# A change to a kernel

A Trainium2 kernel in Tile for eight cores. Each change is traced through the code before it is run; then its result is given, and at the end why.

## The inputs

From the reference program:

~~~python
kernel_name = 'mk_conv_preact_d2_conv_nchw512_53fb84'
~~~

The reference program's inputs, by name, type and shape, before any split over the cores:

~~~text
x: bfloat16 [8, 512, 64, 64]
L0_conv_w_q: bfloat16 [512, 512]
L0_conv_w_off1: bfloat16 [64]
L0_conv_b_off1: bfloat16 [64]
L0_conv_w_off2: bfloat16 [2, 64]
L0_conv_w_kv: bfloat16 [1024, 512]
L0_conv_w_out: bfloat16 [512, 512]
L0_conv_b_out: bfloat16 [512]
L1_conv_conv_w: bfloat16 [32, 512]
L1_conv_conv_b: bfloat16 [32]
L1_conv_dw_w: bfloat16 [32, 1, 3, 3]
L1_conv_dw_b: bfloat16 [32]
L1_conv_fc1_w: bfloat16 [256, 1024]
L1_conv_fc1_b: bfloat16 [256]
L1_conv_fc2_w: bfloat16 [1024, 256]
L1_conv_fc2_b: bfloat16 [1024]
L1_conv_de_w: bfloat16 [32, 1, 3, 3]
L1_conv_de_b: bfloat16 [32]
L1_conv_out_w: bfloat16 [512, 32]
L1_conv_out_b: bfloat16 [512]
~~~

## The kernel

This version passes the check below. Parts that the changes do not touch are left out, as marked.

~~~python
import contextlib
import numpy as np
from concourse import mybir, bass
from concourse.libnrt import (
    PhysicalAddress,
    get_dma_mask_from_physical,
    logical_to_physical_core_id,
)
BF = mybir.dt.bfloat16
F32 = mybir.dt.float32
U32 = mybir.dt.uint32
ACT = mybir.ActivationFunctionType
OP = mybir.AluOpType
AX = mybir.AxisListType
POOL = mybir.EngineType.Pool
NC_ = 8
GROUPS = [list(range(8))]
def input_shard_spec():
    return {}
class Plan:
    caps = {"xc": 5, "S": 2, "P": 4, "Z": 1, "rz": 3, "O": 2, "att": 2, "W": 1, "fo": 4}
    hop = 0.2
    haste = 30.0
    comm = 6.5
    gate = {1: [("On", 2, 3)], 2: [("On", 4, 3), ("out", 0, 0)], 7: [("out", 4, 2)]}
    turn = {"Sp": 1, "Zp": 2, "Op": 2, "H2q": 3}
    def __init__(self, nb, step):
# ... lines 28 to 39 left out
        for n in reversed(self.topo()):
            o = self.ops[n]
            level[n] = o[1] + max(
                [level[c] + (0.0 if c[0] == n[0] else o[4] + self.hop) for c in self.succ[n]], default=o[4]
            )
        self.prio = {n: n[1] * step - level[n] - self.haste * (n[0][0] in "HT") for n in self.ops}
    def topo(self):
        nd = {n: len(o[2]) for n, o in self.ops.items()}
        out = [n for n, k in nd.items() if k == 0]
        for n in out:
            for c in self.succ[n]:
                nd[c] -= 1
                if nd[c] == 0:
                    out.append(c)
        return out
    def add(self, n, engine, length, deps, take=None, post=0.0, until=()):
        self.ops[n] = [engine, length, list(deps), take, post]
        if take:
            self.frees[take, n] = list(until)
    def sample(self, b, nb):
        def o(kind, *a):
            return (kind, b) + a
        add, R4 = self.add, range(4)
        add(o("X"), "SP", 0.6, [], "xc", 3.0, [o("T3e", t) for t in R4])
        for m in R4:
            for jt in range(2):
# ... lines 66 to 104 left out
    def order(self):
# ... lines 106 to 116 left out
        while len(out) < len(self.ops):
            best = None
            for n in ready:
                eng, _, _, take, _ = self.ops[n]
                t = max(engine[eng], earliest[n])
                if eng == "PE" and self.turn.get(n[0], 0) != tiling:
                    t += 0.1
                if take and len(rings[take]) >= self.caps[take]:
                    t0 = freed.get((take, rings[take][-self.caps[take]]))
                    if t0 is None:
                        continue
                    t = max(t, t0)
                if best is None or (t, self.prio[n]) < best[:2]:
                    best = (t, self.prio[n], n)
            t, _, n = best
# ... lines 132 to 139 left out
            for key in owner.get(n, ()):
                last[key] = max(last.get(key, 0.0), end + post + self.hop)
                left[key] -= 1
                if left[key] == 0:
                    freed[key] = last[key]
            for c in self.succ[n]:
                lat = 0.0 if c[0] == n[0] else post + (self.hop if self.ops[c][0] != eng else 0.13)
                earliest[c] = max(earliest[c], end + lat)
                nd[c] -= 1
                if nd[c] == 0:
                    ready.append(c)
        self.end = max(engine.values())
        return out
def kernel(tc, ins, outs):
    nc = tc.nc
    out = outs[0]
    oc_view = out.rearrange("b c h w -> b c (h w)")
    ins = {n: h[:] for n, h in ins.items()}
    x = ins["x"]
    pid = nc.partition_id()
    tabs = [nc.dram_tensor(f"tab{m}", [8192, 64], BF) for m in range(4)]
    ident_np = np.eye(128, dtype=np.float32)
    blk = np.kron(np.eye(8, dtype=np.float32), np.full((16, 16), 1.0 / 16.0, np.float32))
    ident_d = nc.inline_tensor(ident_np)
    blk_d = nc.inline_tensor(blk)
    jj = np.arange(256)
    basep = np.zeros((128, 2, 2), np.float32)
    for jt in range(2):
        for p in range(128):
            j = jt * 128 + p
            basep[p, jt, 0] = (j // 16) * 64.0 / 15.0 - 0.5
            basep[p, jt, 1] = (j % 16) * 64.0 / 15.0 - 0.5
    base_full = np.broadcast_to(basep[:, :, None, None, :], (128, 2, 4, 2, 2)).reshape(128, 32).copy()
    base_d = nc.inline_tensor(base_full)
    goff = np.zeros((128, 2, 4, 2), np.float32)
    goff[:, :, :, 1] = 1.0
    goff_d = nc.inline_tensor(goff.reshape(128, 16).copy())
    msk_np = np.ones((8, 128), np.float32)
    msk_np[7, :] = 0.0
    msk_d = nc.inline_tensor(msk_np)
    with (
        tc.sbuf_pool(name="cst", bufs=1) as cst,
        tc.psum_pool(name="ps", bufs=2) as ps,
        contextlib.ExitStack() as stack,
    ):
        pa = stack.enter_context(tc.sbuf_pool(name="pa", bufs=1))
        wrk = pa
        nc.scalar.preload_act_table_set("natural_log_exp_and_others")
        def psS():
            return ps.tile([128, 1024], F32, name="S", tag="S")
        def psO():
            return ps.tile([128, 512], F32, name="O", tag="O")
        def psZ():
            return ps.tile([128, 512], F32, name="Z", tag="Z", bufs=1)
        def psW():
            return ps.tile([128, 512], F32, name="W", tag="W", bufs=1)
        ident_f = pa.tile([128, 128], F32, name="ident_f")
        nc.scalar.dma_start(out=ident_f[:], in_=ident_d[:])
        blk_f = cst.tile([128, 128], F32, name="blk_f")
        nc.scalar.dma_start(out=blk_f[:], in_=blk_d[:])
        xf = cst.tile([128, 4, 4096], BF, name="xf")
        xs = x[bass.ds(pid, 1)].rearrange("b (k p) h w -> p (b k) (h w)", p=128)
        wq_n = pa.tile([128, 4, 512], BF, name="wq_n")
        for k in range(4):
            for h in range(2):
                nc.sync.dma_start(out=xf[:, k, h * 2048 : h * 2048 + 2048], in_=xs[:, k, h * 2048 : h * 2048 + 2048])
        nc.sync.dma_start(out=wq_n[:], in_=ins["L0_conv_w_q"].rearrange("(t p) c -> p t c", p=128))
        woff1 = pa.tile([128, 1], F32, name="woff1")
        boff1 = pa.tile([128, 1], F32, name="boff1")
        w2b = pa.tile([128, 4], F32, name="w2b")
# ... lines 210 to 219 left out
        base_t = pa.tile([128, 32], F32, name="base_t")
        nc.sync.dma_start(out=base_t[:], in_=base_d[:])
        goff_t = pa.tile([128, 16], F32, name="goff_t")
        nc.sync.dma_start(out=goff_t[:], in_=goff_d[:])
        wkv_n = pa.tile([128, 8, 512], BF, name="wkv_n")
        nc.sync.dma_start(out=wkv_n[:], in_=ins["L0_conv_w_kv"].rearrange("(t p) c -> p t c", p=128))
        wo_n = pa.tile([128, 4, 512], BF, name="wo_n")
        nc.sync.dma_start(out=wo_n[:], in_=ins["L0_conv_w_out"].rearrange("(t p) c -> p t c", p=128))
        convw_n = pa.tile([32, 512], BF, name="convw_n")
        nc.sync.dma_start(out=convw_n[:], in_=ins["L1_conv_conv_w"])
        outw_n = pa.tile([128, 4, 32], BF, name="outw_n")
# ... lines 231 to 233 left out
        f1_n = pa.tile([128, 2, 160], BF, name="f1_n")
# ... lines 235 to 237 left out
        f2a_n = pa.tile([128, 256], BF, name="f2a_n")
        f2b_n = pa.tile([32, 256], BF, name="f2b_n")
        nc.sync.dma_start(out=f2a_n[:], in_=ins["L1_conv_fc2_w"][bass.ds(n0, 128), :])
        nc.sync.dma_start(out=f2b_n[:], in_=ins["L1_conv_fc2_w"][bass.ds(n1, 32), :])
        mask = cst.tile([128, 1], F32, name="mask")
        nc.sync.dma_start(out=mask[:], in_=msk_d[bass.ds(pid, 1), :].rearrange("o p -> p o"))
        f2brow = cst.tile([128, 160], BF, name="f2brow")
# ... lines 245 to 247 left out
        dwb = cst.tile([32, 1], F32, name="dwb")
        nc.gpsimd.dma_start(out=dwb[:], in_=ins["L1_conv_dw_b"].unsqueeze(1))
        dww = pa.tile([128, 9], BF, name="dww")
# ... lines 251 to 254 left out
        dew = pa.tile([128, 9], BF, name="dew")
        outb = cst.tile([128, 4], F32, name="outb")
        bout = cst.tile([128, 4], F32, name="bout")
        f1b = cst.tile([128, 2], F32, name="f1b")
        convb = cst.tile([32, 1], F32, name="convb")
        deb = cst.tile([32, 1], BF, name="deb")
# ... lines 261 to 269 left out
        ident = cst.tile([128, 128], BF, name="ident")
        nc.vector.tensor_copy(ident[:], ident_f[:])
        blk2_f = cst.tile([128, 128], F32, name="blk2_f")
        nc.vector.tensor_scalar(blk2_f[:], blk_f[:], 1.0 / 4096.0, None, op0=OP.mult)
        ones = cst.tile([128, 64], BF, name="ones")
        nc.gpsimd.memset(ones[:], 1.0)
        wkvT = pa.tile([128, 4, 1024], BF, name="wkvT")
        woT = cst.tile([128, 4, 512], BF, name="woT")
        flip = [0]
        def evac(dst, src):
            flip[0] ^= 1
            if flip[0]:
                nc.vector.tensor_copy(dst, src)
            else:
                nc.scalar.copy(dst, src)
        def transpose_weight(dst, src, t0):
            pt = ps.tile([128, 2048], BF, name="TS", tag="S")
            for k in range(4):
                for t in range(4):
                    nc.tensor.transpose(
                        pt[:, k * 512 + t * 128 : k * 512 + t * 128 + 128],
                        src[:, t0 + t, k * 128 : k * 128 + 128],
                        ident[:],
                    )
            for k in (0, 2):
                (nc.scalar.copy if k else nc.vector.tensor_copy)(
                    dst[:, k : k + 2, t0 * 128 : t0 * 128 + 512],
                    pt[:, k * 512 : k * 512 + 1024].rearrange("p (k o) -> p k o", k=2),
                )
# ... lines 299 to 302 left out
        wqp = ps.tile([128, 2048], BF, name="TS", tag="S")
# ... lines 304 to 308 left out
        NB = 5
        st_b = pa.tile([128, 4, NB, 6], F32, name="st_b")
        mv = cst.tile([128, 4, 2], F32, name="mv")
        sa = cst.tile([128, 4], F32, name="sa")
        sq = cst.tile([128, 4], F32, name="sq")
        ND = NB * 512
        for k in range(4):
            for s in range(NB):
                nc.vector.bn_stats(st_b[:, k, s, :], xf[:, k, s * 512 : s * 512 + 512])
            junk = pa.tile([128, 4096 - ND], BF, name="junk", bufs=1)
            nc.scalar.activation(junk[:], xf[:, k, ND:], ACT.Copy, accum_out=sa[:, k : k + 1])
            junk2 = pa.tile([128, 4096 - ND], BF, name="junk2", tag="junk", bufs=1)
            nc.scalar.activation(junk2[:], xf[:, k, ND:], ACT.Square, accum_out=sq[:, k : k + 1])
            nc.vector.bn_aggr(mv[:, k, :], st_b[:, k].rearrange("p s d -> p (s d)"))
        me = cst.tile([128, 2, 4], F32, name="me")
        tmp4 = cst.tile([128, 4], F32, name="tmp4")
# ... lines 325 to 331 left out
        def group_norm(me_ap, ab, eps, wrk):
            pg = psW()
            nc.tensor.matmul(pg[:, 0:8], lhsT=blk_f[:], rhs=me_ap, start=True, stop=True)
            gs = wrk.tile([128, 2, 4], F32, name="gs")
            nc.vector.tensor_copy(gs[:].rearrange("p a b -> p (a b)"), pg[:, 0:8])
            t1 = wrk.tile([128, 4], F32, name="t1")
            nc.vector.tensor_tensor(t1[:], gs[:, 0, :], gs[:, 0, :], op=OP.mult)
            nc.vector.scalar_tensor_tensor(t1[:], gs[:, 1, :], eps, t1[:], op0=OP.add, op1=OP.subtract)
            nc.scalar.activation(t1[:], t1[:], ACT.Ln)
            nc.scalar.activation(ab[:, 0, :], t1[:], ACT.Exp, scale=-0.5)
            nc.vector.scalar_tensor_tensor(ab[:, 1, :], gs[:, 0, :], -1.0, ab[:, 0, :], op0=OP.mult, op1=OP.mult)
            return gs
        ab1 = cst.tile([128, 2, 4], F32, name="ab1")
        cwT = cst.tile([128, 4, 32], BF, name="cwT")
        cb = cst.tile([128, 4], F32, name="cb")
        owp = cst.tile([128, 4, 512], BF, name="owp")
        f1a = cst.tile([128, 256], BF, name="f1a")
        f1e = cst.tile([32, 256], BF, name="f1e")
        f2T = cst.tile([128, 2, 160], BF, name="f2T")
        tap = pa.tile([128, 4], F32, name="tap")
# ... lines 352 to 364 left out
        diag = cst.tile([128, 9, 32], BF, name="diag")
# ... lines 366 to 372 left out
        cws = [cst.tile([128, 4, 64], BF, name=f"cws{i}") for i in range(2)]
        for i in range(2):
            nc.gpsimd.memset(cws[i][:], 0.0)
        ybz = [cst.tile([128, 1], F32, name=f"ybz{i}") for i in range(2)]
        for i in range(2):
            nc.gpsimd.memset(ybz[i][:], 0.0)
        ypad = [cst.tile([128, 10, 66], BF, name=f"ypad{i}") for i in range(2)]
        ystk = [cst.tile([128, 4, 32], BF, name=f"ystk{i}") for i in range(2)]
        for i in range(2):
            nc.gpsimd.memset(ypad[i][:], 0.0)
            nc.gpsimd.memset(ystk[i][:], 0.0)
        def prep_rest():
            pt = ps.tile([128, 512], BF, name="T", tag="W", bufs=1)
            for k in range(4):
                nc.tensor.transpose(pt[:, k * 32 : k * 32 + 32], convw_n[:, k * 128 : k * 128 + 128], ident[0:32, 0:32])
            nc.vector.tensor_copy(cwT[:].rearrange("p a b -> p (a b)"), pt[:, 0:128])
            ow_rep = pa.tile([128, 4, 4, 32], BF, name="ow_rep")
            nc.vector.tensor_copy(ow_rep[:], outw_n[:].unsqueeze(2).broadcast_to([128, 4, 4, 32]))
            pt = ps.tile([128, 512], BF, name="T", tag="W", bufs=1)
            for t in range(4):
                nc.tensor.transpose(pt[:, t * 128 : t * 128 + 128], ow_rep[:, t].rearrange("p s c -> p (s c)"), ident[:])
            ow4 = pa.tile([128, 512], BF, name="ow4")
            nc.vector.tensor_copy(ow4[:], pt[:])
            pb = psW()
            for t in range(4):
                nc.tensor.matmul(
                    pb[:, t : t + 1], lhsT=ow4[0:32, t * 128 : t * 128 + 128], rhs=deb[:], start=True, stop=True
                )
            nc.vector.tensor_tensor(cb[:], pb[:, 0:4], outb[:], op=OP.add)
            for ph in range(4):
                nc.vector.tensor_scalar(owp[:, ph, :], ow4[:], tap[:, ph : ph + 1], None, op0=OP.mult)
            pt = ps.tile([128, 512], BF, name="T", tag="W", bufs=1)
            for t in range(2):
                nc.tensor.transpose(pt[:, t * 128 : t * 128 + 128], f1_n[:, t, 0:128], ident[:])
                nc.tensor.transpose(pt[0:32, 256 + t * 128 : 256 + t * 128 + 128], f1_n[:, t, 128:160], ident[:])
            nc.vector.tensor_copy(f1a[:], pt[:, 0:256])
            nc.vector.tensor_scalar(f1e[:], pt[0:32, 256:512], mask[0:32, :], None, op0=OP.mult)
            pt = ps.tile([128, 512], BF, name="T", tag="W", bufs=1)
            for t in range(2):
                nc.tensor.transpose(pt[:, t * 160 : t * 160 + 128], f2a_n[:, t * 128 : t * 128 + 128], ident[:])
                nc.tensor.transpose(
                    pt[:, t * 160 + 128 : t * 160 + 160], f2b_n[:, t * 128 : t * 128 + 128], ident[0:32, 0:32]
                )
            ptv = pt[:, 0:320].rearrange("p (t n) -> p t n", t=2)
            nc.vector.tensor_copy(f2T[:, :, 0:128], ptv[:, :, 0:128])
            nc.vector.tensor_scalar(f2T[:, :, 128:160], ptv[:, :, 128:160], mask[:], None, op0=OP.mult)
            nc.vector.tensor_scalar(f2brow[:, 128:160], f2brow[:, 128:160], mask[:], None, op0=OP.mult)
        kvT = pa.tile([128, 2, 512], BF, name="kvT")
        kvf = pa.tile([128, 4, 256], BF, name="kvf")
        qall = cst.tile([128, 4, 8, 512], BF, name="qall")
        qcs = [qall[:, m] for m in range(4)]
        qts, gats = {}, {}
        def q_table(m, tbs, first=False):
            if 0 in tbs:
                qts[m] = pa.tile([128, 32, 128], BF, name="qt", bufs=4)
            qt = qts[m]
            tv = tabs[m][:].rearrange("(p t g) c -> p (t g c)", p=128, g=2)
            for tb in tbs:
                pS = psS()
                for t in range(8):
                    tt = tb * 8 + t
                    for k in range(4):
                        nc.tensor.matmul(
                            pS[:, t * 128 : t * 128 + 128],
                            lhsT=xf[:, k, tt::32],
                            rhs=wqs[:, k, m * 128 : m * 128 + 128],
                            start=(k == 0),
                            stop=(k == 3),
                        )
                if first:
                    pbr = psZ()
                    for m in range(4):
                        nc.tensor.matmul(
                            pbr[:, m * 128 : m * 128 + 128],
                            lhsT=bqr[:, m : m + 1].broadcast_to([128, 128]),
                            rhs=ident_f[:],
                            start=True,
                            stop=True,
                        )
                    nc.vector.tensor_copy(brep[:], pbr[:])
                nc.vector.tensor_tensor(
                    qt[:, tb * 8 : tb * 8 + 8, :],
                    pS[:].rearrange("p (t c) -> p t c", t=8),
                    brep[:, m * 128 : m * 128 + 128].unsqueeze(1).broadcast_to([128, 8, 128]),
                    op=OP.add,
                )
                if tb % 2 or tb > 1:
                    lo, hi = (0 if tb == 1 else tb * 1024), tb * 1024 + 1024
                    nc.sync.dma_start(out=tv[:, lo:hi], in_=qt[:].rearrange("p t c -> p (t c)")[:, lo:hi])
        def q_gather(m):
            gat = pa.tile([128, 2, 2, 2, 3, 64], BF, name="gat", bufs=2)
            for jt in range(2):
                for g in range(2):
                    for r in range(2):
                        q = ((jt * 4 + m) * 2 + g) * 2 + r
                        nc.gpsimd.indirect_dma_start(
                            gat[:, jt, g, r].rearrange("p a c -> p (a c)"),
                            None,
                            tabs[m][:],
                            bass.IndirectOffsetOnAxis(ap=idx[:, q : q + 1], axis=0),
                        )
            gats[m] = gat
        def q_sum(m, jts=(0, 1)):
            gat = gats[m]
            for jt in jts:
                q0 = (jt * 4 + m) * 2
                wv = wc[:, q0 : q0 + 2].rearrange("p g r c -> p (g r) c").unsqueeze(3).broadcast_to([128, 4, 2, 64])
                pr = pa.tile([128, 2, 4, 64], BF, name="pr", bufs=2)
                nc.vector.tensor_tensor(
                    pr[:].rearrange("p g (r a) c -> p (g r) a c", a=2),
                    gat[:, jt, :, :, 0:3:2, :].rearrange("p g r a c -> p (g r) a c"),
                    wv,
                    op=OP.mult,
                )
                h2 = pa.tile([128, 2, 2, 64], BF, name="h2", bufs=2)
                nc.vector.tensor_tensor(h2[:], pr[:, :, 0:2, :], pr[:, :, 2:4, :], op=OP.add)
                nc.vector.tensor_tensor(
                    kvT[:, jt, m * 128 : m * 128 + 128].rearrange("p (g c) -> p g c", g=2),
# ... lines 491 to 494 left out
        def q_feats(m):
            pt = ps.tile([128, 512], BF, name="T", tag="W", bufs=1)
            for jt in range(2):
                nc.tensor.transpose(
                    pt[:, jt * 128 : jt * 128 + 128], kvT[:, jt, m * 128 : m * 128 + 128], ident[:]
                )
            nc.vector.tensor_copy(kvf[:, m, :], pt[:, 0:256])
        qss = {}
        def q_turn(m, half):
            if half == 0:
                qss[m] = pa.tile([128, 8, 512], BF, name="qs", bufs=4)
            qv = qss[m][:].rearrange("c r (p t) -> c t (r p)", t=32)
            pt = ps.tile([128, 2048], BF, name="TS", tag="S")
            for tt in range(16):
                nc.tensor.transpose(pt[:, tt * 128 : tt * 128 + 128], qts[m][:, half * 16 + tt, :], ident[:])
            cp = nc.vector.tensor_copy if m == 1 or (m, half) == (3, 0) else nc.scalar.copy
            for tb in range(2 * half, 2 * half + 2):
                cp(
                    qv[:, tb * 8 : tb * 8 + 8, :],
                    pt[:, (tb % 2) * 1024 : (tb % 2) * 1024 + 1024].rearrange("c (t p) -> c t p", t=8),
                )
        def q_send(m, cc):
            cc.remote_dma_broadcast_einops(qcs[m], qss[m][:], remote_sem=cc.sems[m], rearrange="R P S F -> S P R F")
        kv_mine = cst.tile([128, 4, 512], BF, name="kv_mine")
        pkv = {}
        def kv_part(m):
            if m == 0:
                pkv["v"] = psS()
            pv = pkv["v"]
            if m == 2 or m == 3:
                pk = psS()
                ks = (0, 1, 2) if m == 2 else (3,)
            for jt in range(2):
                nc.tensor.matmul(
                    pv[:, jt * 512 : jt * 512 + 512],
                    lhsT=kvf[:, m, jt * 128 : jt * 128 + 128],
                    rhs=wkvT[:, m, 512:1024],
                    start=(m == 0),
                    stop=(m == 3),
                )
            if m == 3:
                nc.scalar.copy(
                    kv_mine[:, :, 256:512].rearrange("p m (t c) -> p t m c", t=2),
                    pv[:].rearrange("p (t m c) -> p t m c", t=2, m=4),
                )
            if m < 2:
                return
            for ot in range(4):
                for k in ks:
                    nc.tensor.matmul(
                        pk[:, ot * 256 : ot * 256 + 256],
                        lhsT=wkvT[:, k, ot * 128 : ot * 128 + 128],
                        rhs=kvf[:, k, :],
                        start=(k == ks[0]),
                        stop=(k == ks[-1]),
                    )
            if m == 2:
                pkv["k"] = pa.tile([128, 1024], F32, name="kpart", tag="tg")
                nc.scalar.mul(pkv["k"][:], pk[:], 0.125)
            else:
                nc.vector.scalar_tensor_tensor(
                    kv_mine[:, :, 0:256],
                    pk[:].rearrange("p (m j) -> p m j", m=4),
                    0.125,
                    pkv["k"][:].rearrange("p (m j) -> p m j", m=4),
                    op0=OP.mult,
                    op1=OP.add,
                )
        wqs = pa.tile([128, 4, 512], BF, name="wqs")
        nm2 = pa.tile([128, 4, 2], BF, name="nm2")
        bqr = pa.tile([128, 4], F32, name="bqr")
        brep = pa.tile([128, 512], F32, name="brep")
        bq = pa.tile([128, 4], F32, name="bq")
        nmf = pa.tile([128, 4], F32, name="nmf")
        xds = xf[:].rearrange("p k (h w) -> p k h w", w=64)
        tg = pa.tile([128, 4, 256], F32, name="tg")
        with tc.manual_schedule():
            gs1 = group_norm(me[:].rearrange("p a b -> p (a b)"), ab1, 1e-5, pa)
            for i in range(5):
                nc.tensor.matmul(warm[:], lhsT=ident[:], rhs=xf[:, 3, i * 512 : i * 512 + 512], start=True, stop=True)
            for k in range(4):
                src = wqp[:, k * 512 : k * 512 + 512]
                if k >= 2:
                    nc.scalar.activation(wqs[:, k, :], src, ACT.Copy, scale=ab1[:, 0, k : k + 1])
                else:
                    nc.vector.tensor_scalar(wqs[:, k, :], src, ab1[:, 0, k : k + 1], None, op0=OP.mult)
            nc.vector.tensor_scalar(nmf[:], gs1[:, 0, :], -1.0, None, op0=OP.mult)
            nc.vector.tensor_copy(nm2[:, :, 0], nmf[:])
            nc.vector.tensor_tensor(nm2[:, :, 1], nmf[:], nm2[:, :, 0], op=OP.subtract)
            pqs = []
            for m2 in range(2):
                pq = psO()
                pqs.append(pq)
                for mm in range(2):
                    m = m2 * 2 + mm
                    for k in range(4):
# ... lines 591 to 596 left out
                        )
            pbq = psW()
            for m in range(4):
                for k in range(4):
# ... lines 601 to 607 left out
            nc.vector.tensor_reduce(
                out=bqr[:], in_=pbq[:, 0:8].rearrange("p (m t) -> p m t", t=2), op=OP.add, axis=AX.X
            )
            nc.vector.tensor_scalar(bq[:], bqr[:], woff1[:], boff1[:], op0=OP.mult, op1=OP.add)
# ... lines 612 to 619 left out
        seen = pa.tile([1, 4, 8], BF, name="seen")
# ... lines 621 to 623 left out
        ):
# ... lines 625 to 632 left out
            off = pa.tile([128, 32], F32, name="off")
            th = nc.scalar.activation(off[:], po[:, 0:32], ACT.Tanh)
            pl = nc.scalar.preload_act_table_set("natural_log_exp_and_others")
            tc.add_manual_dep(
# ... lines 637 to 641 left out
            pp = pa.tile([128, 32], F32, name="pp")
            nc.vector.scalar_tensor_tensor(pp[:], off[:], 4.0 * 64.0 / 15.0, base_t[:], op0=OP.mult, op1=OP.add)
            fl = pa.tile([128, 32], F32, name="fl")
# ... lines 645 to 648 left out
            idf = pa.tile([128, 16, 2], F32, name="idf")
# ... lines 650 to 652 left out
            idx = pa.tile([128, 32], U32, name="idx")
# ... lines 654 to 656 left out
            wt = pa.tile([128, 2, 32], F32, name="wt")
            nc.vector.tensor_tensor(wt[:, 0, :], fl[:], pp[:], op=OP.subtract)
            nc.vector.tensor_scalar(wt[:, 1, :], wt[:, 0, :], 1.0, None, op0=OP.add)
            wneg = pa.tile([128, 2, 32], F32, name="wneg")
            nc.vector.tensor_scalar(wneg[:], wt[:], -1.0, None, op0=OP.mult)
            nc.vector.tensor_tensor(wt[:], wt[:], wneg[:], op=OP.max)
            nc.vector.tensor_scalar(wt[:], wt[:], -1.0, 1.0, op0=OP.mult, op1=OP.add)
            nc.vector.tensor_scalar(wt[:], wt[:], 0.0, None, op0=OP.max)
            wtv = wt[:].rearrange("p n (q d) -> p n q d", d=2)
            wc = pa.tile([128, 16, 2, 2], BF, name="wc")
            for r in range(2):
                for c in range(2):
                    nc.vector.tensor_tensor(wc[:, :, r, c], wtv[:, r, :, 0], wtv[:, c, :, 1], op=OP.mult)
            q_table(1, [0, 1, 2, 3])
            q_gather(1)
# ... lines 672 to 681 left out
            for m in (0, 2):
                for half in range(2):
                    q_turn(m, half)
                    q_turn(m + 1, half)
                q_send(m, cc)
                q_send(m + 1, cc)
                if m == 0:
                    q_sum(2)
            transpose_weight(wkvT, wkv_n, 0)
            transpose_weight(wkvT, wkv_n, 4)
            for m in range(3):
                q_feats(m)
            for m in range(3):
                kv_part(m)
            q_sum(3)
            q_feats(3)
            kv_part(3)
            for m in range(4):
                cc.wait_inc(cc.sems[m], 16, acquire=[qcs[m]])
        xkv = xf[:].rearrange("p m (b n) -> p m b n", n=512)
        with (
            tc.collective(replica_groups=GROUPS, shared_outs=[xf[:]], sems=4) as cc,
            tc.manual_schedule(),
        ):
            for m in range(4):
                if m > 1:
                    nc.gpsimd.tensor_copy(seen[:, m, :], xkv[0:1, m - 2, :, 0])
                cc.remote_dma_broadcast_einops(
                    xkv[:, m], kv_mine[:, m, :], remote_sem=cc.sems[m], repeat="R p f -> S p R f"
                )
                cc.wait_inc(cc.sems[m], 16, acquire=[xkv[:, m]])
            transpose_weight(woT, wo_n, 0)
            prep_rest()
        stack.close()
        wrk = stack.enter_context(tc.sbuf_pool(name="pb", bufs=2, reuse_waits="tile"))
        NST = 7
        stg = [wrk.tile([128, 7, 512], BF, name=f"stg{i}", bufs=1) for i in range(NST)]
        yas = [wrk.tile([128, 8, 64], F32, name=f"ya{i}", bufs=1) for i in range(4)]
        salls = [wrk.tile([128, 8, 8], F32, name=f"sall{i}", bufs=1) for i in range(8)]
        late = [t[:, :, b : b + 2, :] for b in (1, 3, 5) for t in (xkv, qall[:])]
        slots = [[t[:, r - 1, :] for r in range(1, 8)] for t in stg]
        slots += [[t[:, r // 2, r % 2, :] for r in range(1, 8)] for t in late]
        whole = [t[:] for t in stg] + late
        T = {}
        odma, copied, normed = [], {}, {}
        NB = Plan.caps
        def after(later, earlier, why):
            tc.add_manual_dep(
                later.ins,
                earlier.ins.name,
                mybir.DependencyInfo(mybir.DependencyClass.Sync, mybir.DependencyReason.DATA),
                reason=why,
            )
        def X(b):
            T["x", b] = xc = wrk.tile([128, 4, 512], BF, name="xc", bufs=NB["xc"])
            nc.sync.dma_start(
                out=xc[:], in_=x[b].rearrange("(k p) h w -> p k (h w)", p=128)[:, :, bass.ds(pid * 512, 512)]
            )
        def Sp(b, m, jt):
            T["S", b, m, jt] = pS = psS()
            for h in range(2):
                nc.tensor.matmul(
                    pS[:, h * 512 : h * 512 + 512],
                    lhsT=xkv[64 * h : 64 * h + 64, m, b, jt * 128 : jt * 128 + 128],
                    rhs=qcs[m][64 * h : 64 * h + 64, b, :],
                    start=True,
                    stop=True,
                )
        def Se(b, m, jt):
            if jt == 0:
                T["P", b, m] = wrk.tile([128, 2, 2, 512], BF, name="P", bufs=NB["P"])
            P, pS = T["P", b, m], T.pop(("S", b, m, jt))
            nc.scalar.activation(P[:, jt].rearrange("p a b -> p (a b)"), pS[:], ACT.Exp)
        def Zp(b, m):
            T["Z", b, m] = pZ = psZ()
            P = T["P", b, m]
            for jt in range(2):
                for h in range(2):
                    nc.tensor.matmul(
                        pZ[64 * h : 64 * h + 64, :],
                        lhsT=ones[:],
                        rhs=P[:, jt, h, :],
                        start=(jt == 0),
                        stop=(jt == 1),
                    )
        def Zl(b, m):
            pZ = T.pop(("Z", b, m))
            lz = wrk.tile([128, 512], F32, name="lz", bufs=1)
            nc.scalar.activation(lz[:], pZ[:], ACT.Ln)
            T["rz", b, m] = rz = wrk.tile([128, 512], F32, name="rz", bufs=NB["rz"])
            nc.scalar.activation(rz[:], lz[:], ACT.Exp, scale=-1.0)
        def Op(b, m):
            T["O", b, m] = pO = psO()
            P = T["P", b, m]
            for jt in range(2):
                for h in range(2):
                    v0 = 256 + jt * 128 + h * 64
                    nc.tensor.matmul(
                        pO[64 * h : 64 * h + 64, :],
                        lhsT=xkv[:, m, b, v0 : v0 + 64],
                        rhs=P[:, jt, h, :],
                        start=(jt == 0),
                        stop=(jt == 1),
                    )
        def On(b, m):
            if m == 0:
                T["att", b] = wrk.tile([128, 4, 512], BF, name="att", bufs=NB["att"])
            pO, rz = T.pop(("O", b, m)), T.pop(("rz", b, m))
            normed[b, m] = nc.vector.tensor_tensor(T["att", b][:, m, :], pO[:], rz[:], op=OP.mult)
        def Wp(b, ot):
            T["w", b, ot] = pw = psO()
            for m in range(4):
                nc.tensor.matmul(
                    pw[:],
                    lhsT=woT[:, m, ot * 128 : ot * 128 + 128],
                    rhs=T["att", b][:, m, :],
                    start=(m == 0),
                    stop=(m == 3),
                )
        def We(b, ot):
            if ("st", b) not in T:
                T["st", b] = wrk.tile([128, 2, 4], F32, name="st", bufs=8)
            pw, x2 = T.pop(("w", b, ot)), T["x", b]
            nc.vector.scalar_tensor_tensor(
                x2[:, ot, :],
                pw[:],
                bout[:, ot : ot + 1],
                x2[:, ot, :],
                op0=OP.add,
                op1=OP.add,
                accum_out=T["st", b][:, 0, ot : ot + 1],
            )
        def sq(b, ot):
            x2, acc = T["x", b][:, ot, :], T["st", b][:, 1, ot : ot + 1]
            jk = wrk.tile([128, 512], BF, name=f"jk{ot % 2}", bufs=1)
            if ot % 2 == 0:
                nc.scalar.activation(jk[:], x2, ACT.Square, accum_out=acc)
            else:
                nc.vector.scalar_tensor_tensor(jk[:], x2, 1.0, x2, op0=OP.mult, op1=OP.mult, accum_out=acc)
        def Ws(b):
            sall = salls[b]
            cc.remote_dma_broadcast_einops(
                sall[:], T["st", b][:].rearrange("p a b -> p (a b)"), remote_sem=cc.sems[b], repeat="R p f -> S p R f"
            )
            cc.wait_inc(cc.sems[b], 16, acquire=[sall[:]])
        def H1a(b):
            T["me", b] = me2 = wrk.tile([128, 8], F32, name="me2", bufs=4)
            nc.vector.tensor_reduce(out=me2[:], in_=salls[b][:].rearrange("p r f -> p f r"), op=OP.add, axis=AX.X)
        def H1p(b):
            T["pg", b] = pg = psW()
            nc.tensor.matmul(pg[:, 0:8], lhsT=blk2_f[:], rhs=T["me", b][:], start=True, stop=True)
        def H1e(b):
            pg = T["pg", b]
            T["gs", b] = gs = wrk.tile([128, 2, 4], F32, name="gs", bufs=4)
            nc.vector.tensor_copy(gs[:].rearrange("p a b -> p (a b)"), pg[:, 0:8])
            T["t1", b] = t1 = wrk.tile([128, 4], F32, name="t1", bufs=4)
            nc.vector.tensor_tensor(t1[:], gs[:, 0, :], gs[:, 0, :], op=OP.mult)
            nc.vector.scalar_tensor_tensor(t1[:], gs[:, 1, :], 1e-5, t1[:], op0=OP.add, op1=OP.subtract)
        def H1n(b):
            t1 = T["t1", b]
            T["rstd", b] = rstd = wrk.tile([128, 4], F32, name="rstd", bufs=4)
            nc.scalar.activation(t1[:], t1[:], ACT.Ln)
            nc.scalar.activation(rstd[:], t1[:], ACT.Exp, scale=-0.5)
        def H1c(b):
            rstd, gs, cw = T["rstd", b], T["gs", b], cws[b % 2]
            T["nm", b] = nm = wrk.tile([128, 4], BF, name="nm", bufs=4)
            nc.vector.scalar_tensor_tensor(nm[:], gs[:, 0, :], -1.0, rstd[:], op0=OP.mult, op1=OP.mult)
            nc.vector.tensor_tensor(cw[:, :, 0:32], cwT[:], rstd[:].unsqueeze(2).broadcast_to([128, 4, 32]), op=OP.mult)
        def H2p(b):
            pg, nm = T["pg", b], T["nm", b]
            for k in range(4):
                nc.tensor.matmul(
                    pg[0:32, 8:9], lhsT=cwT[:, k, :], rhs=nm[:, k : k + 1], start=(k == 0), stop=(k == 3)
                )
        def H2y(b):
            nc.vector.tensor_tensor(ybz[b % 2][0:32, :], T.pop(("pg", b))[0:32, 8:9], convb[:], op=OP.add)
        def H2q(b):
            T["py", b] = py = psW()
            for k in range(4):
                c0 = 64 * (k % 2)
                nc.tensor.matmul(
                    py[c0 : c0 + 64, :],
                    lhsT=cws[b % 2][:, k, :],
                    rhs=T["x", b][:, k, :],
                    start=(k < 2),
                    stop=(k >= 2),
                )
        def H2e(b):
            py = T.pop(("py", b))
            nc.vector.tensor_scalar(
                ypad[b % 2][:, 1:9, 1:65], py[:].rearrange("p (h w) -> p h w", w=64), ybz[b % 2][:], None, op0=OP.add
            )
# ... lines 874 to 887 left out
        def H3e(b):
            pd = T.pop(("pd", b))
            T["ydc", b] = ydc = wrk.tile([32, 160], BF, name="ydc")
            nc.vector.tensor_scalar(ydc[:, 0:128], pd[0:32, 0:128], dwb[:], None, op0=OP.add)
            nc.vector.tensor_copy(ydc[:, 128:160], pd[0:32, 128:160])
        def H4p(b):
            ydc = T["ydc", b]
            T["pt", b] = pt = ps.tile([128, 512], BF, name="T", tag="W", bufs=1)
            nc.tensor.transpose(pt[:, 0:32], ydc[:, 0:128], ident[0:32, 0:32])
            nc.tensor.transpose(pt[0:32, 32:64], ydc[:, 128:160], ident[0:32, 0:32])
        def H4e(b):
            pt = T.pop(("pt", b))
            T["yd", b] = yd = wrk.tile([128, 2, 32], BF, name="yd")
            nc.vector.tensor_copy(yd[:, 0, :], pt[:, 0:32])
            nc.vector.tensor_copy(yd[0:32, 1, :], pt[0:32, 32:64])
        def H5p(b):
            yd = T["yd", b]
            T["p1", b] = p1 = psW()
            for t in range(2):
                c0 = t * 128
                nc.tensor.matmul(
                    p1[:, t * 32 : t * 32 + 32], lhsT=f1a[:, c0 : c0 + 128], rhs=yd[:, 0, :], start=True, stop=False
                )
                nc.tensor.matmul(
                    p1[:, t * 32 : t * 32 + 32], lhsT=f1e[:, c0 : c0 + 128], rhs=yd[0:32, 1, :], start=False, stop=True
                )
        def H5e(b):
            T["y1", b] = y1 = wrk.tile([128, 64], F32, name="y1", bufs=4)
            nc.vector.tensor_copy(y1[:], T.pop(("p1", b))[:, 0:64])
        def H5s(b):
            ya = yas[b % 4]
            cc.remote_dma_broadcast_einops(ya[:], T["y1", b][:], remote_sem=cc.sems[8 + b], repeat="R p f -> S p R f")
            for d in copied.get((b - 2, 0) if b < 7 else (4, 2), []) + [normed[at] for at in ((2, 3), (4, 3)) if at == (2 * b, 3)]:
                after(cc.last_trigger, d, "slots free")
            cc.wait_inc(cc.sems[8 + b], 16, acquire=[ya[:]])
        def T2a(b):
            ysum = wrk.tile([128, 64], F32, name="ysum")
            nc.vector.tensor_reduce(out=ysum[:], in_=yas[b % 4][:].rearrange("p r f -> p f r"), op=OP.add, axis=AX.X)
            T["yr", b] = yr = wrk.tile([128, 2, 4, 32], BF, name="yr")
            for t in range(2):
                nc.vector.tensor_scalar(
                    yr[:, t],
                    ysum[:, t * 32 : t * 32 + 32].unsqueeze(1).broadcast_to([128, 4, 32]),
                    f1b[:, t : t + 1],
                    None,
                    op0=OP.add,
                )
        def T2p(b):
            yr = T["yr", b]
            T["p2", b] = p2 = psW()
            for t in range(2):
                nc.tensor.matmul(
                    p2[:, 0:160],
                    lhsT=yr[:, t].rearrange("p s c -> p (s c)"),
                    rhs=f2T[:, t, :],
                    start=(t == 0),
                    stop=(t == 1),
                )
        def T2e(b):
            yk = ystk[b % 2]
            p2v = T.pop(("p2", b))[:, 0:160].rearrange("p (h w) -> p h w", w=32)
            fbv = f2brow[:].rearrange("p (h w) -> p h w", w=32)
            for s in range(4):
                dy, dx = s // 2, s % 2
                sl = slice(32 * s, 32 * s + 32)
                nc.vector.tensor_tensor(
                    yk[sl, :, 0 : 32 - dx], p2v[sl, dy : dy + 4, dx:32], fbv[sl, dy : dy + 4, dx:32], op=OP.add
                )
        def T3p(b, ot):
            T["pf", b, ot] = pf = psO()
            pfv = pf[:].rearrange("p (a u b v) -> p u v a b", a=4, u=2, b=32, v=2)
            for ph in range(4):
                nc.tensor.matmul(
                    pfv[:, ph // 2, ph % 2],
                    lhsT=owp[:, ph, ot * 128 : ot * 128 + 128],
                    rhs=ystk[b % 2][:],
                    start=True,
                    stop=True,
                )
        def T3e(b, ot):
            T["fo", b, ot] = fo = wrk.tile([128, 512], BF, name="fo", bufs=NB["fo"])
            nc.vector.scalar_tensor_tensor(
                fo[:], T.pop(("pf", b, ot))[:], cb[:, ot : ot + 1], T["x", b][:, ot, :], op0=OP.add, op1=OP.add
            )
        def T3s(b, ot):
            fo = T.pop(("fo", b, ot))
            piece = 4 * b + ot
            q = piece % 11 if piece < 28 else (11, 12, 6, 7)[piece - 28]
            sem = cc.sems[16 + piece]
            for arm in tc.SwitchCoreId([POOL], n=256):
# ... lines 978 to 984 left out
                if me_ == 0:
                    cc.wait_inc(sem, sum(bin(v).count("1") for v in masks[1:]), acquire=[whole[q]])
                else:
                    cc.remote_dma(
# ... lines 989 to 1014 left out
        work = dict(
            X=X, Sp=Sp, Se=Se, Zp=Zp, Zl=Zl, Op=Op, On=On, Wp=Wp, We=We, sq=sq, Ws=Ws, H1a=H1a, H1p=H1p, H1e=H1e,
# ... lines 1017 to 1019 left out
        bufs = [t[:] for t in salls + yas + stg] + late
# ... lines 1021 to 1028 left out
~~~

## The check

Each version is built for the chip and then run in the instruction-level simulator with its race detector on. The run must end, and the outputs must be finite and agree with the reference within bounds. A version can fail by a data race, a semaphore race, a deadlock, NaN or inf, wrong values, a read of memory that it has not written, or a refusal by the build. The simulator fills memory that was never written with NaN and refuses most reads of bytes that still belong to an earlier tile. Tile gives a tile its slot at its first write; tiles of one tag take their slots in the order in which the code first writes them, while other ready work may be reordered; a deadlock over slots is found when the kernel is built. The race detector takes semaphore waits and drains, with what follows from them, as order. Queue order serves between TensorE's matmuls and transposes, except in the row-tile case below; on another engine it does not order a compute instruction's write after an earlier compute instruction's read, whatever the distance. It also counts as data races, when nothing orders them, two engines on one PSUM bank and 32-partition quadrant, reads included; two matmuls from different row tiles of one tiling mode into one bank and quadrant; and two Pool instructions in which different Q7 cores both read or both write the same 16 partitions, the cores being counted from each operand's start partition. A wait on an engine's compute instruction covers its earlier compute instructions. Most reads of SBUF or PSUM bytes last written under another tensor's name are refused, padding included.

## Change 1, to the kernel above

~~~diff
--- before.py
+++ after.py
@@ -13,7 +13,7 @@
 OP = mybir.AluOpType
 AX = mybir.AxisListType
 POOL = mybir.EngineType.Pool
-NC_ = 8
+LIMIT = 60.0
 GROUPS = [list(range(8))]
 def input_shard_spec():
     return {}
@@ -158,6 +158,7 @@
     x = ins["x"]
     pid = nc.partition_id()
     tabs = [nc.dram_tensor(f"tab{m}", [8192, 64], BF) for m in range(4)]
+    xres = nc.dram_tensor("xres", [8, 128, 2048], BF)
     ident_np = np.eye(128, dtype=np.float32)
     blk = np.kron(np.eye(8, dtype=np.float32), np.full((16, 16), 1.0 / 16.0, np.float32))
     ident_d = nc.inline_tensor(ident_np)
@@ -422,6 +423,7 @@
         qall = cst.tile([128, 4, 8, 512], BF, name="qall")
         qcs = [qall[:, m] for m in range(4)]
         qts, gats = {}, {}
+        rsq = pa.tile([128, 4, 4], F32, name="rsq")
         def q_table(m, tbs, first=False):
             if 0 in tbs:
                 qts[m] = pa.tile([128, 32, 128], BF, name="qt", bufs=4)
@@ -456,6 +458,13 @@
                     brep[:, m * 128 : m * 128 + 128].unsqueeze(1).broadcast_to([128, 8, 128]),
                     op=OP.add,
                 )
+                sqj = pa.tile([128, 1024], BF, name="sqj", tag="junk", bufs=1)
+                nc.scalar.activation(
+                    sqj[:],
+                    qt[:, tb * 8 : tb * 8 + 8, :].rearrange("p t c -> p (t c)"),
+                    ACT.Square,
+                    accum_out=rsq[:, m, tb : tb + 1],
+                )
                 if tb % 2 or tb > 1:
                     lo, hi = (0 if tb == 1 else tb * 1024), tb * 1024 + 1024
                     nc.sync.dma_start(out=tv[:, lo:hi], in_=qt[:].rearrange("p t c -> p (t c)")[:, lo:hi])
@@ -524,19 +533,15 @@
             if m == 2 or m == 3:
                 pk = psS()
                 ks = (0, 1, 2) if m == 2 else (3,)
-            for jt in range(2):
-                nc.tensor.matmul(
-                    pv[:, jt * 512 : jt * 512 + 512],
-                    lhsT=kvf[:, m, jt * 128 : jt * 128 + 128],
-                    rhs=wkvT[:, m, 512:1024],
-                    start=(m == 0),
-                    stop=(m == 3),
-                )
-            if m == 3:
-                nc.scalar.copy(
-                    kv_mine[:, :, 256:512].rearrange("p m (t c) -> p t m c", t=2),
-                    pv[:].rearrange("p (t m c) -> p t m c", t=2, m=4),
-                )
+            if m < 3:
+                for jt in range(2):
+                    nc.tensor.matmul(
+                        pv[:, jt * 512 : jt * 512 + 512],
+                        lhsT=kvf[:, m, jt * 128 : jt * 128 + 128],
+                        rhs=wkvT[:, m, 512:1024],
+                        start=(m == 0),
+                        stop=(m == 3),
+                    )
             if m < 2:
                 return
             for ot in range(4):
@@ -559,6 +564,19 @@
                     pkv["k"][:].rearrange("p (m j) -> p m j", m=4),
                     op0=OP.mult,
                     op1=OP.add,
+                )
+            if m == 3:
+                for jt in range(2):
+                    nc.tensor.matmul(
+                        pv[:, jt * 512 : jt * 512 + 512],
+                        lhsT=kvf[:, m, jt * 128 : jt * 128 + 128],
+                        rhs=wkvT[:, m, 512:1024],
+                        start=(m == 0),
+                        stop=(m == 3),
+                    )
+                nc.scalar.copy(
+                    kv_mine[:, :, 256:512].rearrange("p m (t c) -> p t m c", t=2),
+                    pv[:].rearrange("p (t m c) -> p t m c", t=2, m=4),
                 )
         wqs = pa.tile([128, 4, 512], BF, name="wqs")
         nm2 = pa.tile([128, 4, 2], BF, name="nm2")
@@ -698,11 +716,42 @@
             kv_part(3)
             for m in range(4):
                 cc.wait_inc(cc.sems[m], 16, acquire=[qcs[m]])
+        kmax = pa.tile([128, 4], F32, name="kmax")
+        rmax = pa.tile([128, 4], F32, name="rmax")
+        bnd = cst.tile([128, 1], F32, name="bnd")
+        bnds = cst.tile([128, 8], F32, name="bnds")
+        big = cst.tile([128, 1], F32, name="big")
+        flag = cst.tile([128, 1], F32, name="flag")
+        zb = cst.tile([128, 1], F32, name="zb")
+        bad = cst.tile([128, 1], mybir.dt.int32, name="bad")
+        onesf = cst.tile([128, 128], F32, name="onesf")
+        nc.gpsimd.memset(onesf[:], 1.0)
+        def bound():
+            ksq = pa.tile([128, 1024], BF, name="ksq", tag="junk", bufs=1)
+            nc.vector.tensor_reduce(out=rmax[:], in_=rsq[:], op=OP.max, axis=AX.X)
+            nc.scalar.activation(
+                ksq[:].rearrange("p (m j) -> p m j", m=4), kv_mine[:, :, 0:256], ACT.Square, scale=1.0
+            )
+            pk = psS()
+            for h in range(2):
+                for g in range(2):
+                    c0 = h * 512
+                    nc.tensor.matmul(
+                        pk[64 * g : 64 * g + 64, c0 : c0 + 512],
+                        lhsT=ones[:],
+                        rhs=ksq[:, c0 : c0 + 512],
+                        start=True,
+                        stop=True,
+                    )
+            nc.vector.tensor_reduce(out=kmax[:], in_=pk[:].rearrange("p (m j) -> p m j", m=4), op=OP.max, axis=AX.X)
+            nc.vector.tensor_tensor(rmax[:], rmax[:], kmax[:], op=OP.mult)
+            nc.vector.tensor_reduce(out=bnd[:], in_=rmax[:], op=OP.max, axis=AX.X)
         xkv = xf[:].rearrange("p m (b n) -> p m b n", n=512)
         with (
-            tc.collective(replica_groups=GROUPS, shared_outs=[xf[:]], sems=4) as cc,
+            tc.collective(replica_groups=GROUPS, shared_outs=[xf[:], bnds[:]], sems=5) as cc,
             tc.manual_schedule(),
         ):
+            bound()
             for m in range(4):
                 if m > 1:
                     nc.gpsimd.tensor_copy(seen[:, m, :], xkv[0:1, m - 2, :, 0])
@@ -710,9 +759,82 @@
                     xkv[:, m], kv_mine[:, m, :], remote_sem=cc.sems[m], repeat="R p f -> S p R f"
                 )
                 cc.wait_inc(cc.sems[m], 16, acquire=[xkv[:, m]])
+                if m == 0:
+                    cc.remote_dma_broadcast_einops(
+                        bnds[:].unsqueeze(2), bnd[:], remote_sem=cc.sems[4], repeat="R p f -> S p R f"
+                    )
+                    cc.wait_inc(cc.sems[4], 16, acquire=[bnds[:]])
             transpose_weight(woT, wo_n, 0)
             prep_rest()
+            nc.vector.tensor_reduce(out=big[:], in_=bnds[:], op=OP.max, axis=AX.X)
+            nc.vector.tensor_scalar(big[:], big[:], LIMIT * LIMIT, None, op0=OP.is_le)
+            pu = psW()
+            nc.tensor.matmul(pu[:, 0:1], lhsT=onesf[:], rhs=big[:], start=True, stop=True)
+            nc.vector.tensor_scalar(flag[:], pu[:, 0:1], 127.5, None, op0=OP.is_ge)
+            nc.vector.tensor_scalar(zb[:], flag[:], 200.0, -200.0, op0=OP.mult, op1=OP.add)
+            nc.vector.tensor_scalar(bad[:], flag[:], -1.0, 1.0, op0=OP.mult, op1=OP.add)
+        unsafe = nc.values_load(bad[0:1, 0:1], min_val=0, max_val=1)
         stack.close()
+        def exact(b, pool):
+            att = pool.tile([128, 4, 512], BF, name="attx", bufs=2)
+            for m in range(4):
+                for it in range(4):
+                    po = psO()
+                    for h in range(2):
+                        hs = slice(64 * h, 64 * h + 64)
+                        pS = psS()
+                        nc.tensor.matmul(
+                            pS[:, 0:256],
+                            lhsT=qcs[m][hs, b, it * 128 : it * 128 + 128],
+                            rhs=xkv[hs, m, b, 0:256],
+                            start=True,
+                            stop=True,
+                        )
+                        top = pool.tile([128, 1], F32, name="top", bufs=2)
+                        nc.vector.tensor_reduce(out=top[:], in_=pS[:, 0:256], op=OP.max, axis=AX.X)
+                        nc.vector.tensor_scalar(top[:], top[:], -1.0, None, op0=OP.mult)
+                        pr = pool.tile([128, 256], BF, name="prx", bufs=2)
+                        zs = pool.tile([128, 1], F32, name="zs", bufs=2)
+                        nc.scalar.activation(pr[:], pS[:, 0:256], ACT.Exp, bias=top[:], accum_out=zs[:])
+                        nc.vector.reciprocal(zs[:], zs[:])
+                        nc.vector.tensor_scalar(pr[:], pr[:], zs[:], None, op0=OP.mult)
+                        pt = ps.tile([128, 512], BF, name="T", tag="W", bufs=1)
+                        for jt in range(2):
+                            nc.tensor.transpose(
+                                pt[:, jt * 128 : jt * 128 + 128], pr[:, jt * 128 : jt * 128 + 128], ident[:]
+                            )
+                        prt = pool.tile([128, 256], BF, name="prt", bufs=2)
+                        nc.vector.tensor_copy(prt[:], pt[:, 0:256])
+                        for jt in range(2):
+                            v0 = 256 + jt * 128 + h * 64
+                            nc.tensor.matmul(
+                                po[hs, 0:128],
+                                lhsT=xkv[:, m, b, v0 : v0 + 64],
+                                rhs=prt[:, jt * 128 : jt * 128 + 128],
+                                start=(jt == 0),
+                                stop=(jt == 1),
+                            )
+                    nc.vector.tensor_copy(att[:, m, it * 128 : it * 128 + 128], po[:, 0:128])
+            xb = pool.tile([128, 4, 512], BF, name="xb", bufs=2)
+            nc.sync.dma_start(
+                out=xb[:], in_=x[b].rearrange("(k p) h w -> p k (h w)", p=128)[:, :, bass.ds(pid * 512, 512)]
+            )
+            for ot in range(4):
+                pw = psO()
+                for m in range(4):
+                    nc.tensor.matmul(
+                        pw[:],
+                        lhsT=woT[:, m, ot * 128 : ot * 128 + 128],
+                        rhs=att[:, m, :],
+                        start=(m == 0),
+                        stop=(m == 3),
+                    )
+                nc.vector.tensor_tensor(xb[:, ot, :], xb[:, ot, :], pw[:], op=OP.add)
+            nc.sync.dma_start(out=xres[b], in_=xb[:].rearrange("p k n -> p (k n)"))
+        with tc.sbuf_pool(name="px", bufs=1) as px:
+            with tc.If(unsafe != 0):
+                for b in range(8):
+                    exact(b, px)
         wrk = stack.enter_context(tc.sbuf_pool(name="pb", bufs=2, reuse_waits="tile"))
         NST = 7
         stg = [wrk.tile([128, 7, 512], BF, name=f"stg{i}", bufs=1) for i in range(NST)]
@@ -735,7 +857,12 @@
         def X(b):
             T["x", b] = xc = wrk.tile([128, 4, 512], BF, name="xc", bufs=NB["xc"])
             nc.sync.dma_start(
-                out=xc[:], in_=x[b].rearrange("(k p) h w -> p k (h w)", p=128)[:, :, bass.ds(pid * 512, 512)]
+                out=xc[:],
+                in_=x[b].rearrange("(k p) h w -> p k (h w)", p=128)[:, :, bass.ds(pid * 512, 512)],
+                cond=(unsafe == 0),
+            )
+            nc.sync.dma_start(
+                out=xc[:].rearrange("p k n -> p (k n)"), in_=xres[b], cond=(unsafe != 0)
             )
         def Sp(b, m, jt):
             T["S", b, m, jt] = pS = psS()
@@ -751,7 +878,7 @@
             if jt == 0:
                 T["P", b, m] = wrk.tile([128, 2, 2, 512], BF, name="P", bufs=NB["P"])
             P, pS = T["P", b, m], T.pop(("S", b, m, jt))
-            nc.scalar.activation(P[:, jt].rearrange("p a b -> p (a b)"), pS[:], ACT.Exp)
+            nc.scalar.activation(P[:, jt].rearrange("p a b -> p (a b)"), pS[:], ACT.Exp, scale=flag[:])
         def Zp(b, m):
             T["Z", b, m] = pZ = psZ()
             P = T["P", b, m]
@@ -769,7 +896,7 @@
             lz = wrk.tile([128, 512], F32, name="lz", bufs=1)
             nc.scalar.activation(lz[:], pZ[:], ACT.Ln)
             T["rz", b, m] = rz = wrk.tile([128, 512], F32, name="rz", bufs=NB["rz"])
-            nc.scalar.activation(rz[:], lz[:], ACT.Exp, scale=-1.0)
+            nc.scalar.activation(rz[:], lz[:], ACT.Exp, bias=zb[:], scale=-1.0)
         def Op(b, m):
             T["O", b, m] = pO = psO()
             P = T["P", b, m]
~~~

### Trace

1. The diff in order.
- `NC_` goes and `LIMIT = 60.0` arrives.
- DRAM `xres` [8,128,2048] BF is added.
- `rsq` [128,4,4] F32 is added in `pa`.
- `q_table` gains a ScalarE Square into `sqj` (tag `junk`, bufs 1) with `accum_out=rsq[:, m, tb : tb + 1]`.
- `kv_part` moves the m == 3 value matmuls and the copy behind the key work.
- `bound()` adds `kmax`, `rmax`, `bnd`, `ksq` (tag `junk`) and one S tile.
- The second collective shares `bnds` and has `sems=5`.
- The tail computes `big`, `flag`, `zb`, `bad`; `unsafe` is loaded.
- `exact` runs in pool `px` under `tc.If`.
- `X` has two conditional DMAs.
- `Se` takes `scale=flag[:]`; `Zl` takes `bias=zb[:]`.

2. `NC_`: no printed line uses it apart from its definition.

3. Do `sqj` and `ksq` fit the `junk` slot and read only their own bytes? `junk` is [128, 4096-2560] = 1536 BF, 3072 bytes. The new tiles are 1024 BF, 2048 bytes. `sqj` is never read. `ksq` is written over all 1024 columns (m=4, j=256) and the matmuls read columns 0-511 and 512-1023. No unwritten byte is read there.

4. `kv_part`. For m=0, 1, 2 the matmuls into `pv` come as before, start at m=0. For m=3, `pk` takes the other S slot, four `ot` groups run, the STT drains it, then the two `pv` matmuls with stop=True and the copy follow. `pv` occupies two banks and `pk` another two, so the zero region of a `pk` start cannot touch `pv`'s bits. S has two slots: one is held by `pv`, one is taken by `pk` of m=2 and then by `pk` of m=3 after `nc.scalar.mul`. No third S tile is requested in between: `q_feats(3)` uses W. No slot cycle forms.

5. `bound`, PE side. `lhsT=ones[:]` is [128,64], `rhs` is 512 columns, output is `pk[64*g:64*g+64, c0:c0+512]`: K=128, one bank per h. For g=0 and g=1 the outputs lie in different quadrants, so both starts are independent. Column sums of k squared reach all 128 partitions; the VectorE reduction over j gives [128,4]. Each VectorE instruction has at most one PSUM input. Legal.

6. The bound exchange. `bnds[:].unsqueeze(2)` is [128,8,1], `bnd` is [128,1], matching "R p f -> S p R f". `cc.sems[4]` is the fifth semaphore, with its own wait of 16 and `acquire=[bnds[:]]`; sems 0-3 keep one increment stream each. No wait is shared.

7. Flag arithmetic. `big` becomes 1 or 0, `onesf` sums 128 of them, and `>= 127.5` gives `flag`. flag=1: zb=0, bad=0. flag=0: zb=-200, bad=1. With flag=0, Exp of 0*S is 1, Z=256, and `rz` = exp(-5.5-200), which underflows to zero, so `att` is zero and `We` adds only `bout` to `xres`. That agrees with `exact`, which leaves `bout` out. All cores hold the same eight bounds, so `unsafe` agrees between cores.

8. `X`. Are bytes of `xc` left unwritten? `unsafe == 0` and `unsafe != 0` are complementary, each DMA covering [128, 2048], and `xres` is read only where the `If` has written it. Both writes name the same tile, so Tile orders them.

9. `exact`. S, O and W tiles are used with their own tags. For h=0 and h=1 the score matmuls use rows 0-63 and 64-127 but write separate S tiles, hence separate banks. `po[hs, 0:128]` is filled for both halves before the copy of all 128 partitions. `att` is filled over m (4) and `it` (4) before the projection reads it. Nothing is unwritten here.

10. `rsq`: who writes its 16 columns per partition? The reader is `nc.vector.tensor_reduce(out=rmax[:], in_=rsq[:], op=OP.max, axis=AX.X)`, which takes all of them. There is no memset. For `q_table(1, [0, 1, 2, 3])`, m=1, tb=0..3 write columns (1,0) to (1,3). That call is complete.

11. What does `m` hold at the new line when `first` is true? Inside the tb loop, before the new activation, stands `if first:` with `for m in range(4):` around the `pbr` matmuls. This rebinds the parameter; after it m is 3. The activation below then writes `rsq[:, 3, tb]`, whatever m was passed. The `brep[:, m * 128 : ...]` slice of that trip is also the one of m=3, and any later tb of the same call would use m=3 in `wqs` too.

12. Is there such a call, and for which m? `brep` is written only in that branch, and `q_table(1, ...)`, without `first`, reads it. So a call with `first=True` must come earlier, for m=0, 2 or 3; its line is left out. If its m is 3 the rebinding is harmless. The printed later order is 0,1 then 2,3 for turning and sending (`for m in (0, 2)`), `q_sum(2)` during the m=0 trip and `q_sum(3)` last, so an early table for m=3 would be out of keeping. With m=0, tb=0, the branch writes (3,0); (0,0) has no other printed writer, and the regular m=3, tb=0 trip writes (3,0) again.

13. Could the earlier kernel pass with that rebinding? The existing effect for a one-tb call is a wrong slice of `brep`, a shift made from `nmf`, the negated group means. Such a shift may be too small for the bounds to notice. The passing state therefore does not show that m was 3; it only makes a call with several tb unlikely. The new use is different in kind: it leaves a location without a value instead of a slightly wrong one.

14. Consequence. `rsq` is a new tile of `pa` and its column (0,0) would hold the simulator's NaN fill when `rmax` is reduced. The read is of never-written memory. If it went through silently, the comparison would give 0 and steer to `exact`; the read itself is the first fault.

15. Space. `rsq` adds 64 bytes in `pa`, the `cst` additions are about half a KiB for `onesf` plus small columns, and `px` opens after `stack.close()` and closes before `pb`. Growth is small.

16. Weighing. The collective, flag and conditional paths close by their own lines. The remaining fault is the shadowed `m` beside an uninitialised `rsq`, which would act on every schedule. It depends on one unprinted argument, with 3 the only value that saves it. The forecast is a read of memory never written, in the `rmax` reduction, with real doubt because that call is unseen.

Verdict before the run: it reads memory that it has not written, or goes out of bounds (chance of passing: 36 in 100).

### Result

The version read memory that it had not written, or went out of bounds.

~~~text
concourse.bass_interp.WorkerFailure: Worker process crashed during simulation: 1 (exit code 1), 2 (exit code 1), 3 (exit code 1), 4 (exit code 1), 5 (exit code 1), 6 (exit code 1), 7 (exit code 1), 8 (exit code 1)
Worker 1 raised RuntimeError: Attempt to read data for sbuf tensor rsq_332 (id: 71) accessed memory that's partially uninitialized
(The other workers' errors are in this exception's `raised`, and on stderr.)
~~~

## Trying a fix

Steps 10 to 12 found this: `rsq_332` in the message is the `rsq` tile, partially uninitialized because the `pbr` loop rebinds `m` to 3 before `accum_out=rsq[:, m, tb : tb + 1]`. The skipped column is likely (0,0). The loop needs its own variable, which also corrects the `brep` slice.

~~~diff
--- before.py
+++ after.py
@@ -444,8 +444,8 @@
                 if first:
                     pbr = psZ()
-                    for m in range(4):
+                    for mb in range(4):
                         nc.tensor.matmul(
-                            pbr[:, m * 128 : m * 128 + 128],
-                            lhsT=bqr[:, m : m + 1].broadcast_to([128, 128]),
+                            pbr[:, mb * 128 : mb * 128 + 128],
+                            lhsT=bqr[:, mb : mb + 1].broadcast_to([128, 128]),
                             rhs=ident_f[:],
                             start=True,
~~~

With `m` kept, sixteen (m, tb) trips fill the sixteen columns of `rsq`, and the first table takes its own slice of `brep`. No tile, byte or semaphore is added. The remaining risk is what the first fault hid: the `bnds` exchange, `values_load`, the `If` with `exact`, and the conditional DMAs have not yet been reached. The outlook is moderately good. Chance of passing: 66 in 100.

The patched version passed the check.

The run confirms that a separate index is enough: each column of `rsq` gets its own sum. It does not show which column was missing, whether it was only one, or whether the branch with `exact` ran; the patched version was not run on a chip. The forecast's sixteen trips rest partly on left-out calls. The patch cures the fault and gives up nothing. A memset of `rsq` would have hidden the missing sum and left the wrong `brep` slice.

## Why change 1 failed

The rule is the check's: a VectorE read of memory that was never written is refused, and one missing column is enough, since the reduction into `rmax` takes the whole tile.

Before the change the same shadowing left no hole. After the loop `m` chose only a slice of `brep`, and of `wqs` on a later trip, all of it written, so it could give wrong values, which stayed within the bounds, but no unwritten read.

On a chip the maximum would include leftover SBUF bytes, so the choice between the fast and the exact path could rest on garbage: harm, though not run.

The trace in hindsight. Steps 11, 12 and 14 decided it: the rebinding, the column left without a writer, and the reduction that reads it.

Step 12 took m=0 for the unseen first call, and step 14 named column (0,0) on that ground. The runs show that the argument was not 3 but do not tell 0 from 2.

Step 14 has no support for "the comparison would give 0 and steer to `exact`": that needs NaN to survive three max reductions (into `rmax`, `bnd` and `big`), which nothing printed shows, and real memory may hold any finite value.

The sharing of `junk`, the moved `kv_part` block, the fifth semaphore and the two conditional loads, closed in steps 3 to 8, stand unchanged in the patched version, which passed.

To carry over. When a change adds a use of a function's parameter below an existing loop, check whether that loop reuses the name, and trace the branch that contains it; a wrong index that was mild as a read leaves a hole when it becomes the index of a write into a tile with no memset.
